# A change to a kernel

A Trainium2 kernel in raw Bass. Each change is traced through the code before it is run; then its result is given, and at the end why.

## The inputs

The reference program's inputs, by name, type and shape:

~~~text
x: float32 [1250, 512]
src: int32 [21250]
dst: int32 [21250]
edge_attr_64: float32 [21250, 64]
L0_gnn_Wq: float32 [512, 2048]
L0_gnn_bq: float32 [2048]
L0_gnn_Wk: float32 [512, 2048]
L0_gnn_bk: float32 [2048]
L0_gnn_Wv: float32 [512, 2048]
L0_gnn_bv: float32 [2048]
L0_gnn_Wskip: float32 [512, 2048]
L0_gnn_bskip: float32 [2048]
L0_gnn_Wlin: float32 [2048, 512]
L0_gnn_blin: float32 [512]
L0_gnn_gamma: float32 [512]
L0_gnn_beta: float32 [512]
L0_ffn_gate_w: float32 [4, 512]
L0_ffn_thr_w: float32 [1, 512]
L0_ffn_fc1_w: float32 [4, 512, 512]
L0_ffn_lora_A: float32 [4, 512, 16]
L0_ffn_lora_B: float32 [4, 16, 512]
L0_ffn_fc2_w: float32 [4, 512, 512]
L1_gnn_u: float32 [1, 16]
L1_gnn_W1: float32 [576, 1024]
L1_gnn_b1: float32 [1024]
L1_gnn_W2: float32 [1024, 512]
L1_gnn_b2: float32 [512]
L1_ffn_Wq: float32 [512, 512]
L1_ffn_bq: float32 [512]
L1_ffn_Wk: float32 [512, 512]
L1_ffn_bk: float32 [512]
L1_ffn_Wv: float32 [512, 512]
L1_ffn_bv: float32 [512]
L1_ffn_Wo: float32 [512, 512]
L1_ffn_bo: float32 [512]
L1_ffn_g1: float32 [512]
L1_ffn_beta1: float32 [512]
L1_ffn_g2: float32 [512]
L1_ffn_beta2: float32 [512]
L1_ffn_Wg: float32 [512, 8]
L1_ffn_bg: float32 [8]
L1_ffn_W1: float32 [8, 512, 256]
L1_ffn_b1: float32 [8, 256]
L1_ffn_W2: float32 [8, 256, 512]
L1_ffn_b2: float32 [8, 512]
~~~

## The kernel

This version passes the check below. Parts that the changes do not touch are left out, as marked.

~~~python
from contextlib import ExitStack
import numpy as np
import concourse.bass as bass
from concourse import mybir
F32 = mybir.dt.float32
F32R = mybir.dt.float32r
BF16 = mybir.dt.bfloat16
F16 = mybir.dt.float16
U16 = mybir.dt.uint16
I32 = mybir.dt.int32
ALU = mybir.AluOpType
ACT = mybir.ActivationFunctionType
AX = mybir.AxisListType
N, D = 1250, 512
P = 125
NT = N // P
CH = 2 * P
NC = N // CH
# ... lines 19 to 23 left out
EDGE_D = 64
PARTS = 3 * EDGE_D + 2
BANK = 512
SPANS = [(0, 512), (512, 1024), (1024, N)]
HEADS = 4
# ... lines 29 to 31 left out
class Tick:
    def __init__(self, first=0):
# ... lines 34 to 37 left out
    def enter(self, turn, per):
        self.kept.append((self.base, self.n, per))
        self.base, self.n = self.base + self.n + turn * per, 0
    def leave(self, turns):
        base, n, per = self.kept.pop()
        if self.n != per:
            raise AssertionError(f"a turn counts {self.n}, not {per}")
        self.base, self.n = base, n + turns * per
class Link(Tick):
    def __init__(self, eng, sem):
        super().__init__()
        self.eng, self.sem = eng, sem
    def on(self, eng):
        self.eng = eng
        return self
    def __call__(self, ins):
        ins.then_inc(self.sem, 1)
        self.eng.wait_ge(self.sem, self.step())
def bc(ap, t):
    return ap.rearrange("p (a n) -> p a n", a=1).broadcast_to([ap.shape[0], t, ap.shape[1]])
CREDITS = {"hot_free": 4, "count_copied": 2, "count_stored0": 16, "count_stored1": 16,
# ... lines 59 to 61 left out
class Core:
    def __init__(self, nc, stack):
        self.nc, self.stack = nc, stack
        self.bottom = -(-nc.sbuf_base // 128) * 128
        self.psum = stack.enter_context(nc.psum_tensor("psum", [128, 8, BANK], F32))
# ... lines 67 to 69 left out
        self.credits = {name: stack.enter_context(nc.semaphore(name)) for name in CREDITS}
    def at(self, name, shape, dtype, kb):
        return self.nc.alloc_sbuf_tensor_at(name, shape, dtype, offset=self.bottom + int(kb * 1024))
    def sem(self, name):
        if name in self.credits:
            return self.credits[name]
        self.parts.append(self.nc.alloc_semaphore(name=name))
        return self.parts[-1]
# ... lines 78 to 88 left out
def layer_stats(nc, link, x, s, turn):
# ... lines 90 to 96 left out
    link.eng.wait_ge(s.std_ready, turn)
# ... lines 98 to 119 left out
class NormState:
    def __init__(self, core, kb):
        at = core.at
# ... lines 123 to 132 left out
    def root_at(self, nc, eng, turn):
        eng.wait_ge(self.var_ready, turn)
        nc.scalar.activation(self.sd[:], self.ve[:], ACT.Sqrt).then_inc(self.std_ready, 1)
def prepare(core, g, w, ln):
    nc, at, sem = core.nc, core.at, core.sem
# ... lines 138 to 149 left out
    count = [q.stop - q.start for q in quarter]
# ... lines 151 to 158 left out
    small = at("range_small", [128, 8], F32, 9.5)
# ... lines 160 to 199 left out
    def loaded(eng, i, h):
        if i == LIN:
            eng.wait_ge(lin_in[h % 2], 16 * (h // 2) + 16)
        else:
            eng.wait_ge(raw_in[i], 16 * h + (0 if i in (Q, K) else 16))
# ... lines 205 to 211 left out
    with nc.Block() as block:
        @block.sync
        def _(sp):
            for name, n in CREDITS.items():
                sp.sem_inc(core.credits[name], n)
# ... lines 217 to 254 left out
        def _(pool):
# ... lines 256 to 272 left out
            nc.gpsimd.partition_all_reduce(best[:], cand[:], 128, bass.bass_isa.ReduceOp.max).then_inc(s_best, 1)
            pool.wait_ge(u_done, unit_of(HEADS - 1, 0, 0))
            thin.gpsimd(nc)
        @block.scalar
        def _(act):
# ... lines 278 to 302 left out
            def edge_part(q, n):
# ... lines 304 to 308 left out
                nc.scalar.activation(g.parts[:, quarter[q], n * EDGE_D:(n + 1) * EDGE_D], ring[s][:, 0:count[q], :], ACT.Copy).then_inc(part_ready[s], 1)
# ... lines 310 to 343 left out
            act.wait_ge(kq_rows, HEADS)
# ... lines 345 to 348 left out
            for t in range(NT):
                act.wait_ge(xt_done, t + 1)
                if t == 0:
                    act.wait_ge(u_done, unit_of(HEADS - 1, 2, 0))
# ... lines 353 to 356 left out
            act.dma_start(g.row_store, lin_rows[:]).then_inc(lin_stored, 16)
            act.wait_ge(tu_done, 2)
            thin.scalar(nc, act, ucols)
            for s in range(3):
                act.wait_ge(out_stored[s], 16 * len(range(s, 8 * HEADS, 3)))
            act.wait_ge(lin_stored, 16)
        @block.vector
        def _(dve):
            link = core.link.on(dve)
            def split_lo(i, h):
                dve.wait_ge(hi_done[i], split_count(i, h))
                nc.vector.tensor_tensor(lower(i, h)[:], raw_of(i, h)[:], f32(hi[i][:]), ALU.subtract).then_inc(lo_done[i], 1)
# ... lines 369 to 457 left out
        def _(pe):
# ... lines 459 to 489 left out
            for h in range(HEADS):
                product(h, 0, Q, K)
                bias_rows(h, core.bank(6)[0:16, :], lambda k: bias_t[:, 64 * h + 16 * k:64 * h + 16 * k + 16], K, h == 0, False)
                bias_rows(h, core.bank(6)[0:16, :], lambda k: bias_u[:, 64 * h + 16 * k:64 * h + 16 * k + 16], Q, False,
                          h == HEADS - 1).then_inc(kq_rows, 1)
# ... lines 495 to 514 left out
            pe.wait_ge(added, 4 * HEADS)
            thin.tensor(nc, pe, (g.xt_hi, g.xt_lo))
            nc.tensor.matmul(core.bank(4)[0:P, 0:HEADS * KT], ones[:], bqk[:], start=True, stop=True)
            thin.tensor_turn(nc, pe, g.ident)
def group_range(eng, g, t):
    lo = eng.value_load(g.lohi[0:1, bass.ds(t, 1)], min_val=0, max_val=GROUPS - 1)
    hi = eng.value_load(g.lohi[0:1, bass.ds(t + NT, 1)], min_val=1, max_val=GROUPS)
    return lo, hi
def count_edges(core, g):
    nc, at, sem = core.nc, core.at, core.sem
    base = 165.25
    hot_src = at("hot_src", [P, GROUP, N], BF16, base)
# ... lines 527 to 536 stand in the diff
    rows = g.counts.rearrange("(t p) s -> t p s", p=P)
    with nc.Block() as block:
        @block.vector
        def _(dve):
# ... lines 541 to 543 left out
            with dve.Fori(0, NT) as t:
                lo, hi = group_range(dve, g, t)
                with dve.Fori(lo, hi) as j:
                    for a in range(GROUP):
                        dve.wait_ge(free, turn)
                        dve.reg_add(turn, turn, 1)
                        nc.vector.tensor_scalar(hot_src[:, a, :], g.node_ids[0:P, :], g.src_f[:, bass.ds(GROUP * j + a, 1)],
                                                None, ALU.is_equal)
# ... lines 552 to 561 stand in the diff
            link = Link(pool, agg_link)
# ... lines 563 to 580 stand in the diff
            turn = pe.alloc_register("hot_turn_pe")
            pe.reg_mov(turn, 1)
            with pe.Fori(0, NT // 2) as t2:
                for par in range(2):
                    lo, hi = group_range(pe, g, 2 * t2 + par)
                    acc = core.psum[0:P, 3 * par:3 * par + 3, :].rearrange("p b n -> p (b n)")
                    pe.wait_ge(copied, 2 * t2 + par + 1)
                    att = core.bank(6 + par)[0:P, 0:PARTS]
                    for a, b in SPANS:
                        nc.tensor.matmul(acc[:, a:b], zero[:, 0:P], zero[:, 0:b - a], start=True, stop=False)
                    nc.tensor.matmul(att, zero[:, 0:P], zero[:, 0:PARTS], start=True, stop=False)
                    with pe.Fori(lo, hi) as j:
# ... lines 593 to 607 left out
        def _(act):
            nc.scalar.activation(g.xn_hi[:], g.x[:], ACT.Copy).then_inc(xn_hi_done, 1)
            with act.Fori(0, NT // 2) as t2:
                for par in range(2):
                    acc = core.psum[0:P, 3 * par:3 * par + 3, :].rearrange("p b n -> p (b n)")
                    act.wait_ge(tile_done, 2 * t2 + par + 1)
                    act.wait_ge(stored[par], 16 * t2 + 16)
                    act.wait_ge(sums_free, 2 * t2 + par + 1)
                    nc.scalar.activation(sums[:, par, :], core.bank(6 + par)[0:P, 0:PARTS], ACT.Copy).then_inc(sums_ready, 1)
                    nc.scalar.activation(out[:, par, :], acc[:, 0:N], ACT.Copy).then_inc(copied, 1)
        @block.sync
        def _(sp):
            with sp.Fori(0, NT // 2) as t2:
                for par in range(2):
# ... lines 622 to 629 stand in the diff
    def __init__(self, core):
        self.done, self.hi, self.lo = (core.sem(f"turned{x}") for x in ("", "_hi", "_lo"))
        self.before = -NT
    def again(self):
        self.before += NT
# ... lines 635 to 637 left out
    def tensor(self, core, pe, xs, ident, ready=None):
        for t in range(NT):
            if ready is not None:
                pe.wait_ge(ready, t + 1)
            if t >= 8:
                pe.wait_ge(self.lo, self.before + t - 7)
# ... lines 644 to 647 left out
    def scalar(self, core, act, hi):
        for t in range(NT):
            act.wait_ge(self.done, self.before + t + 1)
            core.nc.scalar.activation(hi[:, :, t * P:(t + 1) * P], self.bank(core, t),
                                      ACT.Copy).then_inc(self.hi, 1)
    def vector(self, core, dve, hi, lo):
        for t in range(NT):
            dve.wait_ge(self.hi, self.before + t + 1)
            core.nc.vector.tensor_tensor(lo[:, :, t * P:(t + 1) * P], self.bank(core, t),
                                         f32(hi[:, :, t * P:(t + 1) * P]), ALU.subtract).then_inc(self.lo, 1)
class Thin:
    ROWS = 8
    def __init__(self, core, name, pads_kb, rows_kb):
        self.core = core
# ... lines 662 to 664 left out
        self.cleared, self.rounded, self.split, self.wide, self.rows_ready, self.done = (
            core.sem(f"{name}_{x}") for x in ("cleared", "rounded", "split", "wide", "rows_ready", "turned"))
# ... lines 667 to 673 left out
    def vector(self, nc, dve, cols):
        dve.wait_ge(self.rounded, 1)
        n = cols.shape[2]
        nc.vector.tensor_tensor(self.lo[:, :, 0:n], cols, f32(self.hi[:, :, 0:n]), ALU.subtract).then_inc(self.split, 1)
    def tensor(self, nc, pe, xt):
        pe.wait_ge(self.split, 1)
# ... lines 680 to 697 left out
        at = core.at
# ... lines 699 to 740 left out
def graph_attention(core, g, w):
    nc, at, sem = core.nc, core.at, core.sem
    scale = 1.0 / np.sqrt(float(D)).item()
# ... lines 744 to 750 stand in the diff
    t_hi, t_lo = at("t_hi", [128, KT, CH], F32R, R), at("t_lo", [128, KT, CH], F32R, R + 4)
    yt_hi, yt_lo = at("yt_hi", [128, KT, CH], F32R, 144), at("yt_lo", [128, KT, CH], F32R, 148)
# ... lines 753 to 756 left out
    S = g.small
    mx, mxc, nb = (at(n, [P, 2], F32, S + i / 32) for i, n in enumerate(("mx", "mxc", "nb")))
    den, rden = (at(n, [P, 2], F32, S + .125 + i / 32) for i, n in enumerate(("den", "rden")))
    raw_in, raw_free, split_hi = sem("heads_in"), sem("heads_free"), sem("heads_hi")
    pp_done, pp_free, pp_hi = sem("pp_done"), sem("pp_free"), sem("pp_hi")
    s_done, s_free, m_ready, e_ready = sem("s_done"), sem("s_free"), sem("m_ready"), sem("e_ready")
    p_ready, tcol_ready = sem("p_ready"), sem("tcol_ready")
# ... lines 764 to 769 stand in the diff
    blank, blank_ready, blank_out = at("slots_blank", [128, D + 1], F32, 5), sem("slots_blank"), sem("slots_blank_out")
    bank = lambda u: core.bank(6 + u % 2)
    score = core.psum[0:P, 0:3, :].rearrange("p b n -> p (b n)")
    rows = g.counts.rearrange("(t p) s -> t p s", p=P)
    PIECES = [(0, 4), (4, 8), (8, 10)]
    LAST_T = 10 * (HEADS * NC - 1) - 2
    AHEAD = 6
    def skip_bank(t):
        return core.bank(3 + t % 3)[0:P, :]
# ... lines 779 to 799 stand in the diff
        def _(sp):
            def matrix_in(store, h, dst=raw1):
                src = store[bass.ds(h, 1)].rearrange("a p k n -> (a p) k n")
                sp.dma_start(dst[:], src).then_inc(raw_in, 16)
            def counts_in(h, c):
                for s in range(2):
                    sp.wait_ge(c_free[s], NC * h + c + 1)
                    sp.dma_start(cnt[:, s, :], rows[bass.ds(2 * c + s, 1), :, :].rearrange("a p s -> (a p) s")
                                 ).then_inc(cl[s], 16)
# ... lines 809 to 817 stand in the diff
            matrix_in(g.vl_store, 0)
            sp.wait_ge(blank_ready, 1)
            sp.dma_start(g.x3_store[N:, :], blank[:, 0:D]).then_inc(blank_out, 16)
            blank_slots(0, 3)
            for h in range(HEADS - 1):
                sp.wait_ge(raw_free, 2 * h + 2)
                matrix_in(g.qk_store, h + 1)
                with sp.Fori(1, NC) as c:
                    counts_in(h, c)
                    blank_slots(26 * h + 5 * c - 2, 5)
                blank_slots(26 * h + 23, 6)
                sp.wait_ge(raw_free, 2 * h + 3)
                matrix_in(g.vl_store, h + 1)
                counts_in(h + 1, 0)
            counts_in(HEADS - 1, 1)
            sp.wait_ge(raw_free, 2 * HEADS)
            for i in range(2):
                sp.dma_start(fin.row0[:, i, :], row_view(g.row_store[i, :])).then_inc(fin_in, 16)
            sp.dma_start(fin.beta[:], row_view(w["beta"])).then_inc(fin_in, 16)
            sp.wait_ge(blank_out, 16 * (2 + 5 * (HEADS - 1)))
            sp.dma_start(fin.gamma[:], row_view(w["gamma"])).then_inc(fin_in, 16)
# ... lines 839 to 841 left out
            for c in range(2, NC):
# ... lines 843 to 846 left out
                counts_in(HEADS - 1, c)
# ... lines 848 to 852 left out
        def _(pool):
            link = core.pool_steps.on(pool)
            nc.gpsimd.memset(blank[:, 0:D], 0.0)
            nc.gpsimd.iota(blank[:, D:D + 1], pattern=[[0, 1]], base=N, channel_multiplier=1,
                           allow_small_or_imprecise_dtypes=True).then_inc(blank_ready, 1)
# ... lines 858 to 863 stand in the diff
                pool.wait_ge(xin_in, 16 * c + 16)
                nc.gpsimd.tensor_tensor(fin.xin[:], fin.xin[:], bc(fin.beta[:], 2), ALU.add).then_inc(xin_ready, 1)
        @block.scalar
        def _(act):
            pp, tp, sub = Tick(), Tick(), Tick()
            def split_in(value, dst):
                act.wait_ge(raw_in, 16 * value)
                if value == 2:
                    act.wait_ge(skip_done, NT)
                nc.scalar.activation(dst[:], (raw0 if value == 1 else raw1)[:], ACT.Copy).then_inc(split_hi, 1)
            def unit_to(dst, rows_=128, n=D, bias=None):
                act.wait_ge(pp_done, 1 + pp.step())
                src = bank((pp.n - 1))[0:rows_, 0:n]
# ... lines 877 to 881 left out
            def t_units(h, c):
                if isinstance(c, int) and c == 0:
                    nc.scalar.activation(tcol[:], g.tcols[:, bass.ds(KT * h, KT)], ACT.Copy).then_inc(tcol_ready, 1)
# ... lines 885 to 887 left out
            def exponentials(s):
                act.wait_ge(m_ready, sub.step())
# ... lines 890 to 892 left out
                unit_to(yt_hi[:, m, :], n=CH)
            def turn_hi(s):
# ... lines 895 to 906 stand in the diff
                if split:
                    split_in(2 * h + 3, m_hi)
                if before is not None:
                    pp.step(2)
                turn_hi(1)
            def last_outputs():
                for m in range(KT):
                    y_unit(m)
                pp.step(2)
                act.wait_ge(g.fc1_in, 16)
                nc.scalar.activation(g.fc1_hi0[:], g.fc1_raw0[:], ACT.Copy).then_inc(g.fc1_top, 1)
# ... lines 918 to 924 stand in the diff
            pp, tp, sub, hi = Tick(), Tick(), Tick(), Tick()
            def split_lo(value, dst_hi, dst_lo):
                dve.wait_ge(split_hi, value)
                nc.vector.tensor_tensor(dst_lo[:], (raw0 if value == 1 else raw1)[:], f32(dst_hi[:]),
                                        ALU.subtract).then_inc(raw_free, 1)
# ... lines 930 to 936 stand in the diff
            def unit_lo(dst_hi, dst_lo, n=D, bias=None):
# ... lines 938 to 944 left out
            def t_units(h):
                for m in range(KT):
                    unit_lo(t_hi[:, m, :], t_lo[:, m, :], CH, g.tcols[:, bass.ds(KT * h + m, 1)])
# ... lines 948 to 964 left out
            def normalise_sum(s, it, tile):
                dve.wait_ge(e_ready, sub.base + sub.n)
# ... lines 967 to 975 left out
            def turn_lo(s):
                for q, (j0, j1) in enumerate(PIECES):
                    dve.wait_ge(tp_hi, tp.step())
                    nc.vector.tensor_tensor(pt_lo[:, j0:j1, s * P:(s + 1) * P], piece(q),
                                            f32(pt_hi[:, j0:j1, s * P:(s + 1) * P]), ALU.subtract).then_inc(tp_free, 1)
            def add_out(c):
                for s in range(2):
                    v, b = unit()
                    dve.wait_ge(pp_done, 1 + v)
                    dst = g.acc[:, bass.ds(2 * c + s, 1), :].rearrange("p a n -> p (a n)")
# ... lines 986 to 989 left out
            def results(c):
# ... lines 991 to 993 left out
                for s in range(2):
                    fin.result(nc, c, s, g.acc).then_inc(xin_used, 1)
# ... lines 996 to 1002 stand in the diff
                    else:
                        skip_add(AHEAD + m)
                it = NC * h + c
                const = [g.cd[:, bass.ds(HEADS * (2 * c + s) + h, 1)] for s in range(2)]
                last_head = isinstance(h, int) and h == HEADS - 1 and isinstance(c, int)
                t_units(h)
                mask(0, it)
                y(0)
                if last_head and c >= 3:
                    moments(c - 3)
                if last_head and c >= 2:
                    edges(c - 2)
                maximum(0, const[0])
                y(1)
                normalise_sum(0, it, 2 * c)
                y(2)
# ... lines 1019 to 1024 stand in the diff
                turn_lo(0)
                if split:
                    split_lo(2 * h + 3, m_hi, m_lo)
                if before is not None:
                    add_out(before)
                turn_lo(1)
            def last_outputs():
# ... lines 1032 to 1038 left out
                y_unit(3)
                add_out(NC - 1)
# ... lines 1041 to 1051 stand in the diff
            pp, tp, sub = Tick(), Tick(), Tick()
            def unit():
                v = pp.step()
                pe.wait_ge(pp_free, v)
                return bank(pp.n - 1)
            def skip(t):
                if t >= 3:
                    pe.wait_ge(skip_added, t - 2)
                for k in range(KT):
                    pe.wait_ge(gs_lo, k + 1)
                    last = three_pass(nc, skip_bank(t), [a[:, k, t * P:(t + 1) * P] for a in (g.xt_hi, g.xt_lo)],
# ... lines 1063 to 1072 left out
            def scores(s, t_end):
                if s == 0:
                    pe.wait_ge(pp_free, t_end + 2)
                pe.wait_ge(s_free, sub.step())
# ... lines 1077 to 1090 left out
            def y_unit(m):
                if m == 0:
                    pe.wait_ge(tp_free, 3 * (tp.base + tp.n) + 3)
                out = unit()
                for j in range(NT):
                    last = three_pass(nc, out[:, 0:CH], [x[:, j, m * 128:(m + 1) * 128] for x in (g.xn_hi, g.xn_lo)],
                                      [x[:, j, :] for x in (pt_hi, pt_lo)], j == 0, j == NT - 1)
                last.then_inc(pp_done, 1)
            def out_units():
                pe.wait_ge(pp_free, pp.base + pp.n + 2)
                for s in range(2):
                    out = unit()
                    for k in range(KT):
# ... lines 1104 to 1110 stand in the diff
                    else:
                        skip(AHEAD + m)
                if before is None:
                    for t in range(AHEAD):
                        skip(t)
                if isinstance(c, int) and c == 0:
                    pe.wait_ge(raw_free, 2 * h + 1)
                t_units(c)
                t_end = pp.base + pp.n
                y(0)
                scores(0, t_end)
                y(1), y(2)
                scores(1, t_end)
                y(3)
                if before is None:
                    pe.wait_ge(skip_added, NT)
                turn(0)
                if before is not None:
                    pe.wait_ge(raw_free, 2 * h + (0 if isinstance(c, int) and c == 0 else 2))
                    out_units()
                turn(1)
            def last_outputs():
# ... lines 1133 to 1139 stand in the diff
ROW = D + 1
def turned_bank(core, i):
    return core.bank(i % 2).rearrange("p (k n) -> p k n", k=KT)
def row_view(ap, rows=P):
    return ap.rearrange("(a n) -> a n", a=1).broadcast_to([rows, ap.shape[0]])
def tiles(ap):
    return ap.rearrange("(t p) d -> p t d", p=P)
def dense_stages(core, g, w):
    nc, at, sem = core.nc, core.at, core.sem
# ... lines 1149 to 1220 left out
    g_done, g_bank, g_hi, g_lo = sem("gh_done"), sem("gh_bank_free"), sem("gh_hi_done"), sem("gh_lo_done")
# ... lines 1222 to 1254 left out
    with nc.Block() as block:
        @block.sync
        def _(sp):
# ... lines 1258 to 1279 left out
            sp.dma_start(b2[:], row_view(w["b2"])).then_inc(rows_in, 16)
# ... lines 1281 to 1283 left out
            sp.dma_start(bo[:], row_view(w["bo"])).then_inc(beta_in, 16)
            sp.dma_start(beta2[:], row_view(w["beta2"])).then_inc(beta_in, 16)
# ... lines 1286 to 1307 left out
            sp.dma_start(bv[:], row_view(w["bv2"])).then_inc(bv_in, 16)
# ... lines 1309 to 1354 left out
        def _(act):
            def first_hi(t):
                act.wait_ge(turned.done, turned.before + t + 1)
                nc.scalar.activation(g.xt_hi[:, :, xt_cols(t)], first_bank(t), ACT.Copy).then_inc(turned.hi, 1)
            def copy_x(t):
                nc.scalar.activation(x[:, t, :], g.acc[:, t, :], ACT.Copy).then_inc(x_copied, 1)
# ... lines 1361 to 1367 left out
            def edge_tops():
                for q in range(3):
                    act.wait_ge(agg_turned, q + 1)
                    nc.scalar.activation(at_both[0:EDGE_D, agg_cols(q)], agg_bank(q), ACT.Copy).then_inc(agg_hi, 1)
# ... lines 1372 to 1378 left out
            def top(dst, src, arrived, made, k, scale=1.0):
                act.wait_ge(arrived, 16)
                nc.scalar.activation(dst[:, k, :], src[:, k, :], ACT.Copy, scale=scale).then_inc(made, 1)
# ... lines 1382 to 1430 left out
            for c in range(NC):
                for m in range(MT):
                    v = MT * c + m
                    act.wait_ge(g_done, v + 1)
                    if v >= 2:
                        act.wait_ge(g_lo, v - 1)
# ... lines 1437 to 1441 left out
                    nc.scalar.activation(gh_hi[:, m, :], relu[:, m % 2, :], ACT.Copy).then_inc(g_hi, 1)
# ... lines 1443 to 1453 left out
            for u in range(total):
# ... lines 1455 to 1457 left out
                if u == first_k:
                    for stored in stash:
                        act.wait_ge(stored, 32 * len(range(stash.index(stored), NC, 2)))
# ... lines 1461 to 1479 left out
        def _(dve):
# ... lines 1481 to 1485 left out
            def first_lo(t):
                dve.wait_ge(turned.hi, turned.before + t + 1)
# ... lines 1488 to 1506 left out
            def edge_bottoms():
                for q in range(3):
                    dve.wait_ge(agg_hi, q + 1)
                    nc.vector.tensor_tensor(at_both[EDGE_D:, agg_cols(q)], agg_bank(q),
                                            f32(at_both[0:EDGE_D, agg_cols(q)]), ALU.subtract).then_inc(agg_lo, 1)
# ... lines 1512 to 1576 left out
            def bottom(dst, src, top_, top_made, n, made, k):
                dve.wait_ge(top_made, n)
                nc.vector.tensor_tensor(dst[:, k, :], src[:, k, :], f32(top_[:, k, :]), ALU.subtract).then_inc(made, 1)
# ... lines 1580 to 1660 left out
            for c in range(NC):
                for m in range(MT):
                    dve.wait_ge(g_hi, MT * c + m + 1)
                    nc.vector.tensor_tensor(gh_lo[:, m, :], relu[:, m % 2, :], f32(gh_hi[:, m, :]),
                                            ALU.subtract).then_inc(g_lo, 1)
# ... lines 1666 to 1733 left out
        def _(pe):
            def first_turn(t):
                pe.wait_ge(all_xs, t + 1)
                if t >= 6:
                    pe.wait_ge(turned.lo, turned.before + t - 5)
# ... lines 1739 to 1741 left out
            def gates():
                pe.wait_ge(turned.lo, turned.before + NT)
# ... lines 1744 to 1807 left out
            pe.wait_ge(turned.lo, turned.before + 2)
            for c in range(NC):
# ... lines 1810 to 1812 left out
                for e in range(1, NE):
# ... lines 1814 to 1816 left out
                    if c == 0 and e == 1:
                        pe.wait_ge(turned.lo, turned.before + 6)
# ... lines 1819 to 1839 left out
            for c in range(NC):
# ... lines 1841 to 1860 left out
                for s in range(2):
# ... lines 1862 to 1865 left out
                    for k in range(MT):
# ... lines 1867 to 1869 left out
                        if s == 0:
                            pe.wait_ge(g_lo, MT * c + k + 1)
# ... lines 1872 to 1875 left out
            for u in range(total):
# ... lines 1877 to 1884 left out
                before = position(u) - 8
                if 0 <= before < ROWS_AT:
                    pe.wait_ge(lo, written(before + 1))
                elif ROWS_AT <= before < ROWS_AT + 2:
                    pe.wait_ge(row_lo, 2 * NT - 1 + before - ROWS_AT)
                elif before >= 0:
                    pe.wait_ge(lo, written(before - 1))
# ... lines 1892 to 1903 left out
def load_q(sp, g, c, part):
    store = g.q_store.rearrange("l m (b r) n -> r l (m b) n", r=64)
    heads = slice(4 * part, 4 * part + 4)
    for half in range(2):
        for side in (0, 64):
            sp.dma_start(f32(g.qs[side:side + 64, half, heads, :]),
                         store[:, half, heads, bass.ds(CH * c, CH)]).then_inc(g.q_in[part], 16)
# ... lines 1911 to 1918 left out
def self_attention(core, g, w):
    nc, at, sem = core.nc, core.at, core.sem
# ... lines 1921 to 1945 left out
    more, per = at("moe_more", [P, NE, NT], F32, 3.0), at("moe_per", [P, NE], F32, 3.3125)
# ... lines 1947 to 1995 left out
    with nc.Block() as block:
        @block.sync
        def _(sp):
            for dst, src in ((g1[:], row_view(w["g1"])), (beta1[:], row_view(w["beta1"])),
                             (wg[:], w["Wg"].rearrange("(k p) n -> p k n", p=128)), (bg[:], row_view(w["bg"]))):
                sp.dma_start(dst, src).then_inc(small_in, 16)
# ... lines 2002 to 2022 left out
        def _(pool):
# ... lines 2024 to 2036 left out
            sub = Tick()
            def chunk(c, steps_, live):
                for n in steps_:
                    if live(n):
                        pool.wait_ge(r_ready, sub.step())
                        nc.gpsimd.tensor_tensor(prob[:, n % 4, :], prob[:, n % 4, :],
                                                rden[:, n % 4:n % 4 + 1].broadcast_to([P, N]), ALU.mult).then_inc(p_ready, 1)
                    if n == 5 and live(-1):
                        pool.wait_ge(scattered, c)
                        nc.gpsimd.tensor_tensor(ids[:], ids[:], later[:], ALU.add).then_inc(ids_done, 1)
                        pool.wait_ge(ids_done, 2 * c - 1)
                        nc.gpsimd.tensor_tensor(rows[:, :, D:D + 1].rearrange("p s a -> p (s a)"), ids[:], zeros[:],
                                                ALU.add).then_inc(ids_done, 1)
                    if n == 6 and not live(0):
                        for e in FIRST_POOL:
                            pool.wait_ge(w_hi, e + 1)
                            nc.gpsimd.tensor_tensor(g.w1_lo[:, e, :, :], g.raw1[:, e, :, :], f32(g.w1_hi[:, e, :, :]),
                                                    ALU.subtract).then_inc(w1_lo_pool, 1)
                    if n == 14 and live(-1):
                        pool.wait_ge(rows_ready, 2 * c)
                        pool.wait_ge(ids_done, 2 * c)
                        pool.wait_ge(placed, c + 1)
                        nc.gpsimd.tensor_tensor(nothing[:], zeros[:], zeros[:], ALU.add)
                        for s in range(2):
                            nc.gpsimd.indirect_dma_start(g.slots_in, bass.IndirectOffsetOnAxis(ap=place_i[:, s:s + 1], axis=0),
                                                         rows[:, s, :], None).then_inc(spread, 16)
                    if n == 15 and live(-1):
                        if not live(0):
                            for i in SECOND_POOL:
                                e = SECOND[i]
                                pool.wait_ge(w_hi, NE + i + 1)
                                nc.gpsimd.tensor_tensor(g.w2_lo[:, e, :, :], g.raw2[:, e, :, :], f32(g.w2_hi[:, e, :, :]),
                                                        ALU.subtract).then_inc(w2_lo_pool, 1)
                        pool.wait_ge(spread, 32 * c)
                        nc.gpsimd.tensor_tensor(passed[:], zeros[:], zeros[:], ALU.add).then_inc(scattered, 1)
# ... lines 2072 to 2074 left out
        def _(act):
            sub, tp, ctx = Tick(), Tick(), Tick()
# ... lines 2077 to 2096 left out
            def chunk(c, steps_, live):
                for n in steps_:
                    if live(n):
                        exponentials(n)
                    if n % 2 == 0 and live(n - 6):
                        context_hi((n - 6) % SUBS // 2)
                    if live(n - 2):
                        turned_hi((n - 2) % SUBS)
                    if n == 4 and isinstance(c, int) and c == 0:
                        act.wait_ge(g.wo_in, 16)
                        nc.scalar.activation(wo_hi[:], raw[:], ACT.Copy).then_inc(wo_h, 1)
                    if n == 6 and not live(0):
                        weights_1(range(NE))
                        weights_2(SECOND[:4])
                    if n in (10, 11) and live(-1):
                        s = n - 10
                        act.wait_ge(gt_done, 2 * (c - 1) + s + 1)
                        nc.scalar.activation(rows_t[:, s, :, :], gate_bank[:, 0:KT * P].rearrange("p (k n) -> p k n", k=KT),
                                             ACT.Copy).then_inc(gt_out, 1)
                if not live(0):
                    weights_2(SECOND[4:])
# ... lines 2118 to 2120 left out
        def _(dve):
            link = core.link.on(dve)
            spans, tp, ctx, exps = Tick(), Tick(), Tick(), Tick()
# ... lines 2124 to 2194 left out
            def places(c):
                before = gate_bank[0:P, 2 * NE:4 * NE].rearrange("p (s e) -> p s e", s=2)
                count = lambda s: gate_bank[0:P, (4 + s) * NE:(5 + s) * NE]
# ... lines 2198 to 2224 left out
            def chunk(c, steps_, live):
                for n in steps_:
                    if live(n - 1):
                        inverse((n - 1) % SUBS)
                    if n % 2 and live(n - 7):
                        context_lo((n - 7) % SUBS // 2)
                    if live(n):
                        maximum(n)
                    if live(n - 3):
                        turned_lo((n - 3) % SUBS)
                    if n == 4 and isinstance(c, int) and c == 0:
                        dve.wait_ge(wo_h, 1)
                        nc.vector.tensor_tensor(wo_lo[:], raw[:], f32(wo_hi[:]), ALU.subtract).then_inc(wo_ready, 1)
                    if n in (OUT, OUT + 1) and live(-1):
                        row_sum(c, n - OUT)
                    if n == 6 and live(-1):
                        moments()
                    if n == 7 and live(-1):
                        scales()
                    if n == 8 and live(-1):
                        centred(c)
                    if n == 9 and live(-1):
                        normal(c)
                    if n == 9 and not live(0):
                        for e in FIRST_DVE[:4]:
                            lower_1(e)
                    if n == 12 and live(-1):
                        gates(c)
                    if n == 13 and live(-1):
                        places(c)
                if not live(0):
                    tile_table()
                    for e in FIRST_DVE[4:]:
                        lower_1(e)
                    for i in SECOND_DVE:
                        lower_2(i)
# ... lines 2261 to 2263 left out
        def _(pe):
            exps, sub, tp, ctx = Tick(), Tick(), Tick(), Tick()
# ... lines 2266 to 2320 left out
            def counts(c):
# ... lines 2322 to 2327 left out
            def chunk(c, steps_, live):
                for n in steps_:
                    if live(n):
                        if n % 8 == 0:
                            pe.wait_ge(g.q_in[n // 8], 64 * c + 64)
                        scores(n)
                    if n in (OUT, OUT + 1) and live(-1):
                        output(c - 1, n - OUT)
                    if live(n - 5):
                        context((n - 5) % SUBS // 2, (n - 5) % 2)
                    if live(n - 2):
                        turn((n - 2) % SUBS)
                    if n in (10, 11) and live(-1):
                        turn_rows(c, n - 10)
                    if n == 12 and live(-1):
                        gates(c)
                    if n == 13 and live(-1):
                        counts(c)
# ... lines 2346 to 2348 left out
    nc, at, sem = core.nc, core.at, core.sem
# ... lines 2350 to 2539 left out
def program(nc, w):
    with ExitStack() as stack:
        core = Core(nc, stack)
        at = core.at
# ... lines 2544 to 2546 left out
        g.small = 1
        ln, g.turned = NormState(core, 2.5), Turned(core)
        core.parts = []
# ... lines 2550 to 2557 left out
        g.agg = at("edge_mean", [P, NT, EDGE_D], F32, 8)
        g.x = at("x_first", [P, NT, D], F32, 182.5)
        g.xn_hi, g.xn_lo = at("xn_hi", [P, NT, D], F32R, 12), at("xn_lo", [P, NT, D], F32R, 32)
        g.xt_hi, g.xt_lo = at("xt_hi", [128, KT, N], F32R, 52), at("xt_lo", [128, KT, N], F32R, 72)
        g.acc, g.gs_acc = at("acc", [P, NT, D], F32, 108), at("gs_acc", [128, KT, D], F32, 157.25)
        g.counts = nc.dram_tensor("edge_counts", [N, N], U16, kind="Internal").ap()
        g.x3_store, g.xs_store = (
            nc.dram_tensor(n, [rows, D], F32, kind="Internal").ap() for n, rows in (("x3_store", N + 128), ("xs_store", N)))
        g.qk_store, g.vl_store = (
            nc.dram_tensor(n, [HEADS, 128, KT, D], F32, kind="Internal").ap() for n in ("qk_store", "vl_store"))
        g.row_store = nc.dram_tensor("row_store", [4, D], F32, kind="Internal").ap()
# ... lines 2569 to 2585 left out
def lay_out(i):
# ... lines 2587 to 2591 left out
    src, dst = (np.concatenate([i[n], np.full(more, N, i[n].dtype)]) for n in ("src", "dst"))
# ... lines 2593 to 2627 left out
~~~

## The check

Each version is built for the chip and then run in the instruction-level simulator with its race detector on. The run must end, and the outputs must be finite and agree with the reference within bounds. A version can fail by a data race, a semaphore race, a deadlock, NaN or inf, wrong values, a read of memory that it has not written, or a refusal by the build. The simulator fills memory that was never written with NaN and refuses most reads of bytes that still belong to an earlier tile.

## Change 1, to the kernel above

~~~diff
--- before.py
+++ after.py
@@ -527,10 +527,11 @@
     hot_dst = at("hot_dst", [P, GROUP, 128], BF16, base + 10)
     zero = at("zero_bf", [128, BANK], BF16, base + 11)
     out = at("counts_out", [P, 2, N], U16, base + 12)
-    sums, count = at("attr_sums", [P, 2, PARTS], F32, 202.5), at("edge_count", [P, NT], F32, 204.25)
+    sums, count = at("attr_sums", [P, 2, PARTS], F32, 202.5), at("edge_count", [P, NT], F32, g.small + 1.375)
     ready, free = sem("hot_ready"), sem("hot_free")
-    sums_ready, sums_free, agg_link, agg_done = sem("sums_ready"), sem("sums_free"), sem("f0_agg_link"), sem("f0_agg_done")
-    counted, inverted, xn_hi_done = sem("f0_counted"), sem("f0_inverted"), sem("f0_xn_hi")
+    sums_ready, sums_free, agg_link = sem("sums_ready"), sem("sums_free"), sem("f0_agg_link")
+    xn_hi_done = sem("f0_xn_hi")
+    g.edge_count = count
     tile_done = sem("count_tile_done")
     copied, zeroed = sem("count_copied"), sem("zeroed")
     stored = [sem("count_stored0"), sem("count_stored1")]
@@ -552,10 +553,6 @@
                         nc.vector.tensor_scalar(hot_dst[:, a, 0:P], g.node_ids[0:P, bass.ds(t * P, P)],
                                                 g.dst_f[:, bass.ds(GROUP * j + a, 1)], None,
                                                 ALU.is_equal).then_inc(ready, 1)
-            dve.wait_ge(agg_done, NT)
-            nc.vector.tensor_scalar(count[:], count[:], 1.0, None, ALU.max).then_inc(counted, 1)
-            dve.wait_ge(counted, 1)
-            nc.vector.reciprocal(count[:], count[:]).then_inc(inverted, 1)
         @block.gpsimd
         def _(pool):
             pool.wait_ge(xn_hi_done, 1)
@@ -563,18 +560,14 @@
             with pool.Fori(0, NT // 2) as t2:
                 link.enter(t2, 2)
                 for par in range(2):
+                    tile = [a[:, bass.ds(2 * t2 + par, 1), :] for a in (g.xn_lo, g.x, g.xn_hi)]
+                    nc.gpsimd.tensor_tensor(tile[0], tile[1], f32(tile[2]), ALU.subtract)
                     pool.wait_ge(sums_ready, 2 * t2 + par + 1)
                     agg = g.agg[:, bass.ds(2 * t2 + par, 1), :].rearrange("p a n -> p (a n)")
                     link(nc.gpsimd.tensor_tensor(agg, sums[:, par, 0:EDGE_D], sums[:, par, EDGE_D:2 * EDGE_D], ALU.add))
                     nc.gpsimd.tensor_copy(count[:, bass.ds(2 * t2 + par, 1)], sums[:, par, 3 * EDGE_D:3 * EDGE_D + 1])
                     nc.gpsimd.tensor_tensor(agg, agg, sums[:, par, 2 * EDGE_D:3 * EDGE_D], ALU.add).then_inc(sums_free, 1)
-                    tile = [a[:, bass.ds(2 * t2 + par, 1), :] for a in (g.xn_lo, g.x, g.xn_hi)]
-                    nc.gpsimd.tensor_tensor(tile[0], tile[1], f32(tile[2]), ALU.subtract)
                 link.leave(NT // 2)
-            pool.wait_ge(sums_free, NT + 2)
-            pool.sem_inc(agg_done, NT)
-            pool.wait_ge(inverted, 1)
-            nc.gpsimd.tensor_tensor(g.agg[:], g.agg[:], count[:].unsqueeze(2).broadcast_to([P, NT, EDGE_D]), ALU.mult)
         @block.tensor
         def _(pe):
             pe.wait_ge(zeroed, 1)
@@ -622,8 +615,6 @@
                     sp.wait_ge(copied, 2 * t2 + par + 3)
                     sp.dma_start(rows[bass.ds(2 * t2 + par, 1), :, :].rearrange("a p s -> (a p) s"),
                                  out[:, par, :]).then_inc(stored[par], 16)
-            for par in range(2):
-                sp.wait_ge(stored[par], 16 * (NT // 2) + 16)
 def f32(ap):
     return ap.bitcast(F32)
 class Turned:
@@ -744,7 +735,7 @@
     m_hi, m_lo = at("qk_hi", [128, KT, D], F32R, 92), at("qk_lo", [128, KT, D], F32R, 100)
     g_hi, g_lo = at("vl_hi", [128, KT, D], F32R, 128), at("vl_lo", [128, KT, D], F32R, 136)
     raw0, raw1 = at("raw0", [128, KT, D], F32, 168), at("raw1", [128, KT, D], F32, 152)
-    row1 = at("skip_rows", [P, 3, D], F32, 178)
+    row1 = at("skip_rows", [128, 3, D], F32, 144)
     fin = g.fin = Finish(core, g)
     g.fc1_raw0, g.fc1_hi0 = at("fc1_raw0", [128, KT, D], F32, 92), at("fc1_hi0", [128, KT, D], F32R, 100)
     R = 160
@@ -764,6 +755,7 @@
     tcol = at("t_col", [128, KT], F32, g.small + .5)
     tp_done, tp_hi, tp_free = sem("tp_done"), sem("tp_hi"), sem("tp_free")
     cl, c_free = [sem("cnt_loaded0"), sem("cnt_loaded1")], [sem("cnt_free0"), sem("cnt_free1")]
+    counted, inverted = sem("edge_counted"), sem("edge_inverted")
     gs_hi, gs_lo, row1_in, row1_ready = sem("skip_hi"), sem("skip_lo"), sem("skip_rows_in"), sem("skip_rows")
     skip_done, skip_added = sem("skip_done"), sem("skip_added")
     fin_in, row0_ready, xin_in, xin_ready, xin_used = (sem(f"fin_{n}") for n in ("rows_in", "row", "x_in", "x_ready", "x_used"))
@@ -779,21 +771,20 @@
     def piece(q):
         j0, j1 = PIECES[q]
         return core.bank(3 + q)[0:P, 0:(j1 - j0) * P].rearrange("p (j n) -> p j n", n=P)
-    def pipeline(eng, chunk, last_outputs, vl_split, counts):
-        chunk(0, 0, None, False)
-        vl_split(0)
+    def pipeline(eng, chunk, last_outputs, counts):
+        chunk(0, 0, None)
         for h in range(HEADS - 1):
-            with eng.Fori(1, NC - 1) as c:
+            chunk(h, 1, 0)
+            with eng.Fori(2, NC - 1) as c:
                 for tick, per in counts:
-                    tick.enter(c - 1, per)
-                chunk(h, c, c - 1, False)
+                    tick.enter(c - 2, per)
+                chunk(h, c, c - 1)
                 for tick, per in counts:
-                    tick.leave(NC - 2)
-            chunk(h, NC - 1, NC - 2, True)
-            chunk(h + 1, 0, NC - 1, False)
-            vl_split(h + 1)
+                    tick.leave(NC - 3)
+            chunk(h, NC - 1, NC - 2)
+            chunk(h + 1, 0, NC - 1)
         for c in range(1, NC):
-            chunk(HEADS - 1, c, c - 1, False)
+            chunk(HEADS - 1, c, c - 1)
         last_outputs()
     with nc.Block() as block:
         @block.sync
@@ -809,9 +800,11 @@
             def blank_slots(first, n):
                 dst = g.slots_in[bass.ds(128 * first, 128 * n), :].rearrange("(i p) d -> p i d", p=128)
                 sp.dma_start(dst, bc(blank[:], n)).then_inc(blank_out, 16)
+            for i, src in enumerate((g.row_store[2, :], g.row_store[3, :], w["blin"])):
+                sp.dma_start(row1[:, i, :], row_view(src, 128)).then_inc(row1_in, 16)
             matrix_in(g.qk_store, 0, raw0)
-            for i, src in enumerate((g.row_store[2, :], g.row_store[3, :], w["blin"])):
-                sp.dma_start(row1[:, i, :], row_view(src)).then_inc(row1_in, 16)
+            for name in ("count_stored0", "count_stored1"):
+                sp.wait_ge(core.credits[name], 16 * (NT // 2) + 16)
             counts_in(0, 0)
             sp.wait_ge(gs_lo, KT)
             sp.wait_ge(raw_free, 1)
@@ -858,6 +851,8 @@
             pool.wait_ge(row1_in, 48)
             link(nc.gpsimd.tensor_tensor(row1[:, 0, :], row1[:, 0, :], row1[:, 1, :], ALU.add))
             nc.gpsimd.tensor_tensor(row1[:, 0, :], row1[:, 0, :], row1[:, 2, :], ALU.add).then_inc(row1_ready, 1)
+            pool.wait_ge(inverted, 1)
+            nc.gpsimd.tensor_tensor(g.agg[:], g.agg[:], g.edge_count[:].unsqueeze(2).broadcast_to([P, NT, EDGE_D]), ALU.mult)
             pool.wait_ge(fin_in, 64)
             nc.gpsimd.tensor_tensor(fin.row0[:, 0, :], fin.row0[:, 0, :], fin.row0[:, 1, :], ALU.add).then_inc(row0_ready, 1)
             for c in range(NC):
@@ -895,12 +890,16 @@
                 for q, (j0, j1) in enumerate(PIECES):
                     act.wait_ge(tp_done, 6 + tp.step())
                     nc.scalar.activation(pt_hi[:, j0:j1, s * P:(s + 1) * P], piece(q), ACT.Copy).then_inc(tp_hi, 1)
-            def chunk(h, c, before, split):
+            def chunk(h, c, before):
+                first = isinstance(c, int) and c == 1
+                split = isinstance(c, int) and c == NC - 1 and h < HEADS - 1
                 units = [lambda m=m: y_unit(m) for m in range(KT)] if before is not None else [lambda: None] * KT
                 t_units(h, c)
                 units[0]()
                 exponentials(0)
                 units[1](), units[2]()
+                if first:
+                    split_in(2 * h + 2, g_hi)
                 exponentials(1)
                 units[3]()
                 turn_hi(0)
@@ -918,7 +917,7 @@
             for k in range(KT):
                 nc.scalar.activation(g_hi[:, k, :], g.gs_acc[:, k, :], ACT.Copy).then_inc(gs_hi, 1)
             split_in(1, m_hi)
-            pipeline(act, chunk, last_outputs, lambda h: split_in(2 * h + 2, g_hi), ((pp, 10), (tp, 6), (sub, 2)))
+            pipeline(act, chunk, last_outputs, ((pp, 10), (tp, 6), (sub, 2)))
         @block.vector
         def _(dve):
             link = core.link.on(dve)
@@ -930,7 +929,7 @@
             def skip_add(t):
                 dve.wait_ge(row1_ready, 1)
                 dve.wait_ge(skip_done, t + 1)
-                nc.vector.tensor_tensor(g.acc[:, t, :], skip_bank(t), row1[:, 0, :], ALU.add).then_inc(skip_added, 1)
+                nc.vector.tensor_tensor(g.acc[:, t, :], skip_bank(t), row1[0:P, 0, :], ALU.add).then_inc(skip_added, 1)
             def unit():
                 v = pp.step()
                 return v, bank(pp.n - 1)
@@ -996,7 +995,9 @@
             def moments(c):
                 dve.wait_ge(xin_used, 2 * c + 2)
                 fin.moments(nc, link, c, g.acc)
-            def chunk(h, c, before, split):
+            def chunk(h, c, before):
+                first = isinstance(c, int) and c == 1
+                split = isinstance(c, int) and c == NC - 1 and h < HEADS - 1
                 def y(m):
                     if before is not None:
                         y_unit(m)
@@ -1019,6 +1020,8 @@
                 mask(1, it)
                 if last_head and c >= 2:
                     results(c - 2)
+                if first:
+                    split_lo(2 * h + 2, g_hi, g_lo)
                 maximum(1, const[1])
                 y(3)
                 normalise_sum(1, it, 2 * c + 1)
@@ -1041,11 +1044,14 @@
             for k in range(KT):
                 dve.wait_ge(gs_hi, k + 1)
                 nc.vector.tensor_tensor(g_lo[:, k, :], g.gs_acc[:, k, :], f32(g_hi[:, k, :]), ALU.subtract).then_inc(gs_lo, 1)
+            nc.vector.tensor_scalar(g.edge_count[:], g.edge_count[:], 1.0, None, ALU.max).then_inc(counted, 1)
+            dve.wait_ge(counted, 1)
+            nc.vector.reciprocal(g.edge_count[:], g.edge_count[:]).then_inc(inverted, 1)
             skip_add(0)
             split_lo(1, m_hi, m_lo)
             for t in range(1, AHEAD):
                 skip_add(t)
-            pipeline(dve, chunk, last_outputs, lambda h: split_lo(2 * h + 2, g_hi, g_lo),
+            pipeline(dve, chunk, last_outputs,
                      ((pp, 10), (tp, 6), (sub, 2), (hi, 8), (link, 10)))
         @block.tensor
         def _(pe):
@@ -1104,7 +1110,7 @@
                         last = three_pass(nc, out[0:P, :], [x[:, k, s * P:(s + 1) * P] for x in (yt_hi, yt_lo)],
                                           [x[:, k, :] for x in (g_hi, g_lo)], k == 0, k == KT - 1)
                     last.then_inc(pp_done, 1)
-            def chunk(h, c, before, split):
+            def chunk(h, c, before):
                 def y(m):
                     if before is not None:
                         y_unit(m)
@@ -1133,7 +1139,7 @@
                 for m in range(KT):
                     y_unit(m)
                 out_units()
-            pipeline(pe, chunk, last_outputs, lambda h: None, ((pp, 10), (tp, 2), (sub, 2)))
+            pipeline(pe, chunk, last_outputs, ((pp, 10), (tp, 2), (sub, 2)))
 TILES = (N + 8 * 127) // 128
 NE = 8
 SLOTS = -(-N // 128) * 128
~~~

### Trace

1. Hunks in order.
   - count_edges: `count` moves from 204.25 to `g.small + 1.375` (2.375 KB, 40 bytes). The semaphores agg_done, counted and inverted go, and `g.edge_count` is set.
   - DVE tail (max, reciprocal): removed.
   - Pool: the xn_lo subtraction moves ahead of `sums_ready`. The tail (sums_free wait, agg_done, inverted wait, multiply) is removed.
   - SP tail: the waits on `stored[par]` are removed.
   - graph_attention: `row1` goes from 178 to 144 with 128 rows. Semaphores edge_counted and edge_inverted are added.
   - `pipeline`: vl_split is gone. c = 1 is peeled from the Fori, which now runs `Fori(2, NC - 1)`.
   - SP: the row loads come first, and count_stored0/1 are waited for before `counts_in(0, 0)`.
   - Pool: the multiply of `g.agg` is added.
   - ACT and DVE chunks: the vl split moves inside `chunk(h, 1, 0)`.
   - DVE: `row1[0:P, 0, :]` in skip_add, and max and reciprocal before `skip_add(0)`.
   - PE: signatures only.

2. Are the count stores still finished before their DRAM rows are read? Each of count_stored0/1 starts with credit 16 and gets 5 stores of 16, giving 96. The new wait is `16 * (NT // 2) + 16` = 96, the full total, ahead of `counts_in(0, 0)` on the same queue. The source `out` spans 177.25 to about 182.13 KB. The early writers whose addresses are printed are raw0 at 168–176, row1 at 144–150, t_hi/t_lo at 160–168 and raw1 at 152–160. None of them touches it. The places of cnt and the probability buffers are left out, but cnt itself is loaded after this wait.

3. Does row1 at 144 (3*512*4 = 6144 bytes, 144–150) meet yt_hi (144, 4000 bytes) and yt_lo (148)? The first y unit is in `chunk(0, 1, 0)`. PE has by then passed `pe.wait_ge(skip_added, NT)` in chunk (0, 0), and ACT writes yt_hi only after pp_done of that y unit. All ten skip_adds are therefore over. Pool's reads of row1 end at row1_ready, which skip_add waits for. Three loads give row1_in 48, the awaited value.

4. Edge counts. Pool writes `count` column by column in the earlier block, and DVE first reads it in the next block. The old unsignalled last multiply and xn_lo writes crossed that same block boundary to their readers. DVE does max, `wait_ge(counted, 1)`, reciprocal, inc inverted, and Pool waits for inverted. Pool issues row1_ready before that wait, and DVE needs row1_ready only afterwards at `skip_add(0)`, so there is no cycle. Other users of byte 2.375 KB are not printed. The early xn_lo subtraction needs xn_hi, which `pool.wait_ge(xn_hi_done, 1)` covers. The link count per turn stays 2.

5. Tick arithmetic. NC = 5. The Fori runs c = 2, 3, with `enter(c - 2, per)` at turns 0 and 1 and `leave(NC - 3)` = 2 turns. The peeled chunk steps pp by 10 by itself, so the per-head total is 10 (c=0) + 10 + 20 + 10, as before. The split values are 2h+2 at c = 1 (2, 4, 6, 8) and 2h+3 at c = 4 for h < 3 (3, 5, 7), the old sequence.

6. Could the V split overwrite g_hi while PE still reads it? ACT reaches `split_in(2 * h + 2, g_hi)` after waiting for pp_done of chunk 1's t units and its first three y units. PE issues those after the `out_units()` of chunk (h, 0), and matmuls complete in program order by the Trainium skill's tensor engine page. For h = 0, `act.wait_ge(skip_done, NT)` covers the skip matmuls. The new V is needed by `out_units` in chunk (h, 1), where PE waits `raw_free >= 2h + 2`. That wait stands after turn(0), and DVE's split_lo needs nothing that PE issues after it, so this pair is sound.

7. Who else waits for raw_free 2h+2? SP does, in unchanged code:
   `sp.wait_ge(raw_free, 2 * h + 2)`, `matrix_in(g.qk_store, h + 1)`, then `with sp.Fori(1, NC) as c: counts_in(h, c)`.
   For h = 0, SP has issued `counts_in(0, 0)`, waited for raw_free 1, loaded vl 0 and blanked slots 0–2. It now waits for raw_free 2. The count rows for c = 1 are not yet issued.

8. raw_free values by hand. split_lo(1) before the pipeline gives 1. Before the change, `vl_split(0)` ran right after chunk (0, 0) and gave 2 before any mask of chunk 1. Now DVE runs chunk (0, 0) with no split, then chunk (0, 1, 0) in this order: t_units, `mask(0, it)` with it = 1, y(0), maximum(0), y(1), `normalise_sum(0, it, 2 * c)`, y(2), `mask(1, it)`, and only then `split_lo(2 * h + 2, g_hi, g_lo)`, whose `.then_inc(raw_free, 1)` makes 2.

9. Do the masks need counts of c = 1? The mask body is left out. `cnt` has only `cnt[:, s, :]` for s = 0, 1, one slot per tile of a chunk, and `counts_in` refills both for every (h, c), signalling cl[s]. Chunk 1's tiles must use rows 2 and 3, loaded by `counts_in(0, 1)`. The calls carrying the chunk index `it` are mask and normalise_sum, and all of them for s = 0 stand before split_lo. Whichever of them waits on cl[0] for its second load (32) waits for a DMA that SP has not issued.

10. Cycle: SP waits for raw_free 2. DVE must pass the s = 0 count use of chunk (0, 1) to give it. That needs cl[0] from `counts_in(0, 1)`, which stands behind SP's wait. Could another queue load the counts? The only printed counts_in calls are on SP. Could raw_free reach 2 elsewhere? Its only printed increment is in split_lo, and the next value is this one. PE, ACT and Pool cannot break it: ACT gets no m_ready for the masked tile, PE gets no s_free, and Pool waits for the final rows.

11. Other trips. For h = 1, `sp.wait_ge(raw_free, 4)` again precedes `counts_in(1, 1)`, with the same shape. For the last head, `counts_in(HEADS - 1, 1)` is issued before `sp.wait_ge(raw_free, 2 * HEADS)`, so it would be sound, but it is never reached.

12. Weighing. Buffers, ticks and the moved count stores hold on the printed lines. The moved V split puts raw_free 2 behind the use of counts that SP loads only after raw_free 2, on every schedule. The one unseen link is the cl wait in mask or normalise_sum. Without it the counts would be read unordered, which the version before could hardly pass. The forecast is a hang in head 0, chunk 1.

Verdict before the run: it deadlocks (chance of passing: 4 in 100).

### Result

The version deadlocked.

~~~text
DeadlockException: Deadlock detected!
simulate(): machine quiescent with 50 timeline(s) still parked — deadlock:
  core 0 I-2155: parked on SemWait { wait: SyncWait { sync_type: semaphore, id: 198, ant_name: Some("heads_free"), wait_mode: sem_ge_imm, wait_value: Some(2), wait_reg: None }, receive_overhead_ns: 0 }
  core 0 I-2333: parked on SemWait { wait: SyncWait { sync_type: semaphore, id: 217, ant_name: Some("fin_rows_in"), wait_mode: sem_ge_imm, wait_value: Some(64), wait_reg: None }, receive_overhead_ns: 35 }
  core 0 I-2389: parked on SemWait { wait: SyncWait { sync_type: semaphore, id: 202, ant_name: Some("m_ready"), wait_mode: sem_ge_imm, wait_value: Some(3), wait_reg: None }, receive_overhead_ns: 8 }
[cut]
~~~

## Trying a fix

Steps 7 to 10 found this fault: I-2155 is the wait for heads_free 2, and I-2389, at m_ready 3, awaits the first tile of chunk (0, 1). The repair issues `counts_in(h, 1)` before that wait for every h, covering step 11 and keeping the moved split.

~~~diff
--- before.py
+++ after.py
@@ -814,7 +814,9 @@
             blank_slots(0, 3)
             for h in range(HEADS - 1):
+                counts_in(h, 1)
+                blank_slots(26 * h + 3, 5)
                 sp.wait_ge(raw_free, 2 * h + 2)
                 matrix_in(g.qk_store, h + 1)
-                with sp.Fori(1, NC) as c:
+                with sp.Fori(2, NC) as c:
                     counts_in(h, c)
                     blank_slots(26 * h + 5 * c - 2, 5)
~~~

`counts_in(h, 1)` waits only for the count slots that chunk (h, 0) frees, and that chunk needs nothing SP issues later. DVE can then reach split_lo and raise raw_free to 2h + 2. Each head still blanks slots five times, over the same rows, so blank_out keeps its total. The risks left are unprinted users of the new place of `count`, and the readers of `g.agg`, whose multiply no longer ends at a block boundary before this stage. Chance of passing: 85 in 100.

The patched version passed the check.

The passing run confirms that the wait cycle is gone and that nothing behind it fails in the simulator; it was not run on a chip. The patch cures the fault and keeps the moved split. It gives up only that SP reaches its `raw_free` wait before issuing the counts of c = 1. "Each head still blanks slots five times" holds for the `HEADS - 1` trips of that loop; `blank_out` counts `2 + 5 * (HEADS - 1)`. That `counts_in(h, 1)` waits only for slots that chunk (h, 0) frees rests on left-out lines, those that give `c_free` its credit and raise it; the pass agrees with it.

## Why change 1 failed

The deciding rule comes from the code: a queue does not pass its own wait, so a load that stands behind a wait cannot feed the work that must come before the signal. Before the change, `vl_split(0)` and `vl_split(h + 1)` ran straight after the chunk with c = 0, so `raw_free` reached 2h + 2 before any count of c = 1 was needed. A chip would hang too (not run); the Trainium skill's page on debugging hangs names unsatisfiable semaphore waits as a cause.

The trace in hindsight. The forecast was right. Steps 7 to 10 decided it, with the cycle at the correct head and chunk.

Step 5 is false in "the per-head total is 10 (c=0) + 10 + 20 + 10, as before": for head 0, chunk 0 has `before` None, so it counts only 4 pp units (KT = 4 t units, no y or out units), giving 44. Later heads count 50. The conclusion about turns and split values stands. Step 2's list of the early writers with printed addresses is short: `g_hi` and `g_lo` (128–144), `m_hi` and `m_lo` (92–108), `g.acc` (108–128) and `blank` (from 5) are written early too. None of them touches `out`, so its conclusion stands.

Step 9 rested on the left-out mask and normalise_sum bodies, and step 10's "PE gets no s_free" on unprinted lines. The stall at `m_ready` 3, and the pass once the counts of c = 1 were issued earlier, support step 9. The exact DVE wait and the place where PE stood are not in the printed part of the message. The new places of `count` and the `g.agg` multiply, open in step 4 and in the try's forecast, raised no error in the run of the patched version.

To carry over. When a signalling step is moved later on one engine, find each wait for its value on the other queues, and check that nothing issued behind those waits is needed by the work now standing before the signal.
